# A change to a kernel

A Trainium2 kernel in Tile. Each change is traced through the code before it is run; then its result is given, and at the end why.

## The inputs

From the reference program:

~~~python
kernel_name = 'mk_adj_preln_d2_adj_1024_4aee23'
def setup_inputs(seed: int = 0):
    np.random.seed(seed)
    _w = jnp.asarray
    def _rec_inputs():
        import jax
        import jax.numpy as jnp
        _gk = jax.random.key(seed)
        x = -0.0003929 + 0.9999 * jax.random.normal(jax.random.fold_in(_gk, 1), (32, 512, 1024), jnp.float32)
        _a = jax.random.bernoulli(jax.random.fold_in(_gk, 2), 0.015625, (512, 512))
        _a = jnp.logical_or(_a, jnp.swapaxes(_a, -1, -2))
        _a = jnp.logical_or(_a, jnp.eye(512, dtype=bool))
        _af = _a.astype(jnp.float32)
        _af = _af * jax.random.uniform(jax.random.fold_in(_gk, 3), (512, 512), jnp.float32, 0.05, 0.198159)
        adj = _af
        return x, adj
    x, adj = _rec_inputs()
    def _L0_gnn_setup():
        import jax, jax.numpy as jnp
        import numpy as np
        NEG_SLOPE = 0.01
        key = jax.random.key(seed)
        k1, k2, k3, k4, k5 = jax.random.split(key, 5)
        B, C, N, O = (32, 512, 1024, 512)
        x = jax.random.normal(k1, (B, C, N), dtype=jnp.float32)
        wq = jax.random.normal(k2, (C,), dtype=jnp.float32) * (1.0 / np.sqrt(C))
        wk = jax.random.normal(k3, (C,), dtype=jnp.float32) * (1.0 / np.sqrt(C))
        wm = jax.random.normal(k4, (O, C), dtype=jnp.float32) * (1.0 / np.sqrt(C))
        bm = jax.random.normal(k5, (O,), dtype=jnp.float32) * 0.01
        return {'x': x, 'wq': wq, 'wk': wk, 'wm': wm, 'bm': bm}
    _L0_gnn_all = _L0_gnn_setup()
    _L0_gnn_in = {k: v for k, v in _L0_gnn_all.items() if k in ('wq', 'wk', 'bm', )}
    del _L0_gnn_all
    def _L1_gnn_setup():
        import jax, jax.numpy as jnp
        import numpy as np
        DIM = 199
        K_HOP = 3
        def _khop_support(n, k):
            A = np.eye(n, dtype=np.float64)
            idx = np.arange(n)
            A[idx, (idx + 1) % n] = 1.0
            A[(idx + 1) % n, idx] = 1.0
            S = np.linalg.matrix_power(A, k)
            return (S > 0).astype(np.float32)
        key = jax.random.key(seed)
        kx, kk = jax.random.split(key)
        batch, n, f = (256, DIM, 1024)
        x = jax.random.normal(kx, (batch, n, f), dtype=jnp.float32)
        support = jnp.asarray(_khop_support(n, K_HOP))
        limit = float(np.sqrt(6.0 / (n + n)))
        kernel = jax.random.uniform(kk, (n, n), minval=-limit, maxval=limit, dtype=jnp.float32)
        bias = jnp.zeros((f,), dtype=jnp.float32)
        return {'x': x, 'support': support, 'kernel': kernel, 'bias': bias}
    _L1_gnn_all = _L1_gnn_setup()
    _L1_gnn_in = {k: v for k, v in _L1_gnn_all.items() if k in ('bias', )}
    del _L1_gnn_all
    return {
        "x": x,
        "adj": adj,
        "L0_gnn_wq": _L0_gnn_in["wq"],
        "L0_gnn_wk": _L0_gnn_in["wk"],
        "L0_gnn_bm": _L0_gnn_in["bm"],
        "L1_gnn_bias": _L1_gnn_in["bias"],
    }
~~~

## The kernel

This version passes the check below.

~~~python
from contextlib import ExitStack
import concourse.bass as bass
import concourse.tile as tile
from concourse import mybir
from concourse.bass import ts
from concourse.masks import make_identity, make_lower_triangular, make_upper_triangular
from concourse._compat import with_exitstack
F32 = mybir.dt.float32
BF16 = mybir.dt.bfloat16
U32 = mybir.dt.uint32
AF = mybir.ActivationFunctionType
ALU = mybir.AluOpType
AX = mybir.AxisListType
P = 128
HALF = 512
SLOPE = 0.01
EPS = 1e-5
DATA = 126
PAIRS = 63
QUAD = 32
ROUND = 12582912.0
FAR = -1.0e30
ORDER = (4, 3, 5, 2, 6, 1, 7, 0, 8)
DONE = mybir.DependencyInfo(mybir.DependencyClass.Sync, mybir.DependencyReason.DATA)
@with_exitstack
def kernel_body(
    ctx: ExitStack,
    tc: tile.TileContext,
    x: bass.AP,
    adj: bass.AP,
    wq: bass.AP,
    wk: bass.AP,
    bm: bass.AP,
    bias: bass.AP,
    out: bass.AP,
):
    nc = tc.nc
    B, C, N = x.shape
    NC = C // P
    NN = N // P
    NH = N // HALF
    NB = N // DATA + 1
    NQ = N * QUAD // P
    W = C + 1
    HP = P // 2
    const = ctx.enter_context(tc.tile_pool(name="const", bufs=1))
    xp = ctx.enter_context(tc.tile_pool(name="xp", bufs=7))
    yp = ctx.enter_context(tc.tile_pool(name="yp", bufs=7))
    hp = ctx.enter_context(tc.tile_pool(name="hp", bufs=NC))
    vp = ctx.enter_context(tc.tile_pool(name="vp", bufs=6))
    vsp = ctx.enter_context(tc.tile_pool(name="vsp", bufs=5))
    tp = ctx.enter_context(tc.tile_pool(name="tp", bufs=3))
    gp = ctx.enter_context(tc.tile_pool(name="gp", bufs=4))
    wp = ctx.enter_context(tc.tile_pool(name="wp", bufs=1))
    sp = ctx.enter_context(tc.tile_pool(name="sp", bufs=2))
    dr = ctx.enter_context(tc.tile_pool(name="dr", bufs=1, space=bass.MemoryType.DRAM))
    ps = ctx.enter_context(tc.tile_pool(name="ps", bufs=2, space=bass.MemoryType.PSUM))
    ps_s = ctx.enter_context(tc.tile_pool(name="ps_s", bufs=1, space=bass.MemoryType.PSUM))
    adjn = gp.tile([P, NC, C], F32, tag="G", name="adjn")
    nc.sync.dma_start(adjn, adj.rearrange("(r p) c -> p r c", p=P))
    wqk = const.tile([P, NC, QUAD], F32, name="wqk")
    nc.vector.memset(wqk, 0.0)
    nc.scalar.dma_start(wqk[:, :, 0], wq.rearrange("(c p) -> p c", p=P))
    nc.scalar.dma_start(wqk[:, :, 1], wk.rearrange("(c p) -> p c", p=P))
    bm_sb = const.tile([P, NC], F32, name="bm_sb")
    nc.scalar.dma_start(bm_sb, bm.rearrange("(c p) -> p c", p=P))
    bias_sb = const.tile([P, N], F32, name="bias_sb")
    nc.scalar.dma_start(bias_sb, bias.partition_broadcast(P))
    ident = const.tile([P, P], F32, name="ident")
    make_identity(nc, ident)
    before = const.tile([P, P], F32, name="before")
    make_lower_triangular(nc, before, diag=False)
    low = const.tile([P, P], F32, name="low")
    make_lower_triangular(nc, low, diag=True)
    up = const.tile([P, P], F32, name="up")
    make_upper_triangular(nc, up, diag=False)
    mask_a = const.tile([P, HP], F32, name="mask_a")
    nc.vector.tensor_copy(mask_a[0:HP, :], before[0:HP, 0:HP])
    nc.vector.tensor_copy(mask_a[HP:P, :], low[HP:P, HP:P])
    mask_b = const.tile([P, HP], F32, name="mask_b")
    nc.vector.tensor_copy(mask_b[0:HP, :], up[0:HP, 0:HP])
    nc.vector.tensor_copy(mask_b[HP:P, :], up[HP:P, HP:P])
    nc.vector.memset(mask_b[:, 0:1], 1.0)
    ones = const.tile([P, P], F32, name="ones")
    nc.vector.memset(ones, 1.0)
    eps_sb = const.tile([P, 1], F32, name="eps_sb")
    nc.vector.memset(eps_sb, EPS)
    nbm = const.tile([P, NC], F32, name="nbm")
    nc.vector.tensor_scalar(nbm, bm_sb, -1.0, None, ALU.mult)
    vds = [dr.tile([NB * P, W], F32, name=f"vd_{i}") for i in range(2)]
    tds = [dr.tile([NB * HP, 3 * W], F32, name=f"td_{i}") for i in range(2)]
    qds = [dr.tile([P // QUAD, NQ], F32, name=f"qd_{i}") for i in range(2)]
    pad = vp.tile([P, W], F32, tag="v", name="pad")
    nc.vector.memset(pad, 0.0)
    nc.vector.memset(pad[:, C : C + 1], FAR)
    for i in range(2):
        for h in range(NB):
            nc.sync.dma_start(vds[i][ts(h, P), :], pad)
    wmT = const.tile([P, NC, C], F32, name="wmT")
    for c in range(NC):
        pt = ps.tile([P, HALF], F32, tag="mm", name=f"pt_{c}")
        for o in range(NC):
            nc.tensor.transpose(pt[:, ts(o, P)], adjn[:, o, ts(c, P)], ident)
        nc.vector.tensor_copy(wmT[:, c, :], pt)
    wsq = const.tile([P, NC, C], F32, name="wsq")
    nc.gpsimd.tensor_tensor(wsq, adjn, adjn, ALU.mult)
    steps = []
    def at(t, f, *args):
        steps.append((t, len(steps), f, args))
    class Batch:
        pass
    def load(s, c):
        t = xp.tile([P, N], F32, tag="x", name=f"x_{s.b}_{c}")
        nc.sync.dma_start(t, x[s.b, ts(c, P), :])
        s.x[c] = t
    def reload(s, c):
        t = yp.tile([P, N], F32, tag="y", name=f"y_{s.b}_{c}")
        nc.sync.dma_start(t, x[s.b, ts(c, P), :])
        s.x[c] = t
    def shift(s, c):
        nc.gpsimd.tensor_scalar(s.x[c], s.x[c], bm_sb[:, c : c + 1], 1.0, ALU.add, ALU.mult)
    def stats(s, layer, c):
        if c == 0:
            s.mv = sp.tile([P, NC, 2], F32, tag=f"mv{layer}", name=f"mv{layer}_{s.b}")
        st = sp.tile([P, NH, 6], F32, tag=f"st{layer}", name=f"st{layer}_{s.b}_{c}")
        for i in range(NH):
            nc.vector.bn_stats(st[:, i, :], s.x[c][:, ts(i, HALF)])
        nc.vector.bn_aggr(s.mv[:, c, :], st.rearrange("p i s -> p (i s)"))
    def norm(s, layer):
        std = sp.tile([P, NC], F32, tag=f"std{layer}", name=f"std{layer}_{s.b}")
        nc.scalar.activation(std, s.mv[:, :, 1], AF.Sqrt, bias=eps_sb)
        s.rstd = sp.tile([P, NC], F32, tag=f"rstd{layer}", name=f"rstd{layer}_{s.b}")
        nc.vector.reciprocal(s.rstd, std)
        s.nmr = sp.tile([P, NC], F32, tag=f"nmr{layer}", name=f"nmr{layer}_{s.b}")
        nc.vector.scalar_tensor_tensor(s.nmr, s.mv[:, :, 0], -1.0, s.rstd, ALU.mult, ALU.mult)
        s.h = []
    def relu(s, layer, c):
        h = s.x[c]
        if layer == 1:
            h = hp.tile([P, N], F32, tag="h", name=f"h_{s.b}_{c}")
        nc.scalar.activation(
            h, s.x[c], AF.Relu, bias=s.nmr[:, c : c + 1], scale=s.rstd[:, c : c + 1]
        )
        s.h.append(h)
        if layer == 1:
            nc.gpsimd.tensor_tensor(s.x[c], s.x[c], bias_sb, ALU.add)
    def scores(s):
        pq = ps_s.tile([P, NQ], F32, tag="small", name=f"pq_{s.b}")
        for c in range(NC):
            for g in range(P // QUAD):
                nc.tensor.matmul(
                    pq[ts(g, QUAD), :], wqk[:, c, :], s.h[c][:, ts(g, NQ)],
                    start=(c == 0), stop=(c == NC - 1),
                )
        s.qr = sp.tile([P, NQ], F32, tag="qr", name=f"qr_{s.b}", bufs=1)
        nc.vector.tensor_copy(s.qr, pq)
        qd = qds[s.b % 2]
        nc.sync.dma_start(qd, s.qr[0:P:QUAD, :])
        s.qrow = wp.tile([P, N], F32, tag="qrow", name=f"qrow_{s.b}")
        nc.sync.dma_start(s.qrow, qd.rearrange("g n -> (g n)").partition_broadcast(P))
    def columns(s):
        pr = ps_s.tile([P, NQ // P, P], F32, tag="small", name=f"pr_{s.b}")
        for i in range(NQ // P):
            nc.tensor.transpose(pr[:, i, :], s.qr[:, ts(i, P)], ident)
        s.qk = sp.tile([P, 2, NN], F32, tag="qk", name=f"qk_{s.b}")
        for t in range(2):
            nc.vector.tensor_copy(
                s.qk[:, t, :].rearrange("p (g i) -> p g i", i=NQ // P),
                pr.rearrange("p i (g r) -> p g i r", r=QUAD)[:, :, :, t],
            )
    def factors(s):
        qmax = sp.tile([P, 1], F32, tag="qmax", name=f"qmax_{s.b}")
        nc.vector.tensor_reduce(qmax, s.qrow, AX.X, ALU.max)
        s.nq = sp.tile([P, 2], F32, tag="nq", name=f"nq_{s.b}")
        nc.vector.tensor_scalar(s.nq[:, 0:1], qmax, -1.0, None, ALU.mult)
        nc.vector.tensor_scalar(s.nq[:, 1:2], qmax, -SLOPE, None, ALU.mult)
        s.top = sp.tile([P, NN], F32, tag="top", name=f"top_{s.b}")
        nc.vector.tensor_scalar(s.top, s.qk[:, 1, :], qmax, 0.0, ALU.add, ALU.max)
        s.B = sp.tile([P, NN], F32, tag="B", name=f"B_{s.b}", bufs=4)
        nc.scalar.activation(s.B, s.top, AF.Exp, scale=SLOPE - 1.0)
        s.cnt = sp.tile([P, 3, NN], F32, tag="cnt", name=f"cnt_{s.b}")
        s.sgn = sp.tile([P, NN], F32, tag="sgn", name=f"sgn_{s.b}")
    def rank(s, j):
        qc = s.qk[:, 0, j : j + 1]
        junk = wp.tile([P, N], BF16, tag="junk", name=f"junk_{s.b}_{j}")
        first = 0.0
        if j:
            nc.vector.tensor_scalar(
                junk[:, 0 : j * P], s.qrow[:, 0 : j * P], qc, None, ALU.is_le, ALU.add,
                accum_out=s.cnt[:, 0, j : j + 1],
            )
            first = s.cnt[:, 0, j : j + 1]
        nc.vector.tensor_scalar(
            junk[:, j * P :], s.qrow[:, j * P :], qc, first, ALU.is_lt, ALU.add,
            accum_out=s.cnt[:, 1, j : j + 1],
        )
        nc.vector.scalar_tensor_tensor(
            junk[:, ts(j, P)], s.qrow[:, ts(j, P)], qc, before, ALU.is_equal, ALU.mult,
            accum_out=s.cnt[:, 2, j : j + 1],
        )
    def lower(s, j):
        junk = wp.tile([P, N], BF16, tag="junk2", name=f"junk2_{s.b}_{j}")
        nc.scalar.activation(
            junk, s.qrow, AF.Sign, bias=s.qk[:, 1, j : j + 1], accum_out=s.sgn[:, j : j + 1]
        )
    def pairs(rk, name, s):
        n = rk.shape[1]
        pair = sp.tile([P, n], F32, tag=f"pair{name}", name=f"pair{name}_{s.b}")
        nc.vector.tensor_scalar(pair, rk, 0.5, -0.25, ALU.mult, ALU.add)
        nc.vector.tensor_scalar(pair, pair, ROUND, -ROUND, ALU.add, ALU.add)
        block = sp.tile([P, n], F32, tag=f"block{name}", name=f"block{name}_{s.b}")
        nc.vector.tensor_scalar(
            block, pair, 1.0 / PAIRS, 0.5 / PAIRS - 0.5, ALU.mult, ALU.add
        )
        nc.vector.tensor_scalar(block, block, ROUND, -ROUND, ALU.add, ALU.add)
        return pair, block
    def to_rows(s, i):
        n = NN // 2
        j = slice(i * n, i * n + n)
        rk = sp.tile([P, n], F32, tag="rk", name=f"rk_{s.b}_{i}")
        nc.vector.tensor_tensor(rk, s.cnt[:, 1, j], s.cnt[:, 2, j], ALU.add)
        pair, block = pairs(rk, "q", s)
        nc.vector.tensor_scalar(rk, rk, float(HP), 1.0, ALU.mult, ALU.add)
        nc.vector.scalar_tensor_tensor(rk, pair, 1.0 - P, rk, ALU.mult, ALU.add)
        s.idx[i] = sp.tile([P, n], U32, tag="idx", name=f"idx_{s.b}_{i}", bufs=4)
        nc.vector.scalar_tensor_tensor(s.idx[i], block, HP + 1.0, rk, ALU.mult, ALU.add)
    def from_rows(s):
        rk = sp.tile([P, NN], F32, tag="rk2", name=f"rk2_{s.b}")
        nc.vector.tensor_scalar(rk, s.sgn, -0.5, N / 2.0, ALU.mult, ALU.add)
        nc.vector.tensor_scalar(rk, rk, ROUND, -ROUND, ALU.add, ALU.add)
        pair, block = pairs(rk, "r", s)
        s.idg = sp.tile([P, NN], U32, tag="idg", name=f"idg_{s.b}", bufs=3)
        nc.vector.scalar_tensor_tensor(s.idg, pair, 1.0, block, ALU.add, ALU.add)
        nc.vector.scalar_tensor_tensor(rk, pair, -2.0, rk, ALU.mult, ALU.add)
        s.arg = sp.tile([P, 2, NN], F32, tag="arg", name=f"arg_{s.b}", bufs=3)
        nc.vector.tensor_scalar(s.arg[:, 0, :], rk, SLOPE - 1.0, 1.0, ALU.mult, ALU.add)
        nc.vector.tensor_tensor(rk, rk, s.top, ALU.mult)
        nc.vector.tensor_scalar(rk, rk, SLOPE - 1.0, None, ALU.mult)
        nc.vector.scalar_tensor_tensor(
            s.arg[:, 1, :], s.arg[:, 0, :], s.nq[:, 0:1], rk, ALU.mult, ALU.add
        )
    def value(s, j):
        pv = ps.tile([P, HALF], F32, tag="mm", name=f"pv_{s.b}_{j}")
        for c in range(NC):
            nc.tensor.matmul(
                pv, s.h[c][:, ts(j, P)], wmT[:, c, :], start=(c == 0), stop=(c == NC - 1)
            )
        s.pv[j] = pv
    def spread(s, j):
        v = vp.tile([P, W], F32, tag="v", name=f"v_{s.b}_{j}")
        nc.scalar.copy(v[:, 0:C], s.pv.pop(j))
        s.v[j] = v
    def scatter(s, j):
        v = s.v.pop(j)
        nc.gpsimd.tensor_copy(v[:, C:W], s.qk[:, 0, j : j + 1])
        i = nc.gpsimd.indirect_dma_start(
            vds[s.b % 2][:, :],
            bass.IndirectOffsetOnAxis(ap=s.idx[j // 4][:, j % 4 : j % 4 + 1], axis=0),
            v[:, :], None,
        )
        for k in s.sc:
            tc.declare_no_dep(
                i.ins, k, query=mybir.DependencyQuery.ANY_SYNC, reason="ranks differ, so rows do"
            )
        s.sc.append(i.ins)
    def fetch(s):
        for i in range(0, NB, 3):
            t = vsp.tile([P, 3, W], F32, tag="vs", name=f"vs_{s.b}_{i}")
            for n in range(3):
                h = ORDER[i + n]
                s.vs[h] = t[:, n, :]
                d = nc.sync.dma_start(t[:, n, :], vds[s.b % 2][ts(h, P), :])
                for k in s.sc:
                    tc.add_manual_dep(d.ins, k.name, DONE, reason="any of them may hold a row")
    def keep(s):
        td = tds[s.b % 2]
        for h in range(NB):
            nc.sync.dma_start(td[ts(h, HP), 2 * W :], s.vs[h][0:HP, :])
    def weights(s):
        q = sp.tile([P, 2, NB], F32, tag="q", name=f"q_{s.b}")
        for h in range(NB):
            nc.vector.tensor_copy(q[:, 0, h : h + 1], s.vs[h][:, C:W])
            nc.vector.tensor_copy(q[:, 1, NB - 1 - h : NB - h], s.vs[h][:, C:W])
        s.w = sp.tile([P, 2, NB], F32, tag="w", name=f"w_{s.b}")
        nc.scalar.activation(s.w[:, 0, :], q[:, 0, :], AF.Exp, bias=s.nq[:, 0:1])
        nc.scalar.activation(
            s.w[:, 1, :], q[:, 1, :], AF.Exp, bias=s.nq[:, 1:2], scale=SLOPE
        )
        e = sp.tile([P, 2, NB], F32, tag="e", name=f"e_{s.b}")
        nc.vector.memset(e, 0.0)
        for h in range(NB - 2, -1, -1):
            nc.vector.tensor_tensor(
                e[:, :, h : h + 1], e[:, :, h + 1 : h + 2], s.w[:, :, h + 1 : h + 2], ALU.add
            )
        pd = ps_s.tile([P, NB], F32, tag="small", name=f"pd_{s.b}")
        for k, mask in enumerate((mask_a, mask_b)):
            nc.tensor.matmul(pd[ts(k, HP), :], mask, s.w[:, k, :], start=True, stop=False)
            nc.tensor.matmul(
                pd[ts(k, HP), :], ones[:, 0:HP], e[:, k, :], start=False, stop=True
            )
        s.den = sp.tile([P, NB], F32, tag="den", name=f"den_{s.b}")
        nc.vector.tensor_copy(s.den, pd)
    def stationary(s, i):
        s.sm[i] = []
        for k, (mask, row) in enumerate(((mask_a, 0), (mask_b, HP))):
            m = sp.tile([P, HP], F32, tag="sm", name=f"sm_{s.b}_{i}_{k}", bufs=6)
            nc.vector.tensor_scalar(
                m, mask, s.w[:, k, NB - 1 - i : NB - i], ident[:, row : row + 1],
                ALU.mult, ALU.add,
            )
            s.sm[i].append(m)
    def scan(s, i):
        p = ps.tile([P, C], F32, tag="sc", name=f"sc_{s.b}_{i}", bufs=3)
        for k, h in enumerate((NB - 1 - i, i)):
            nc.tensor.matmul(
                p[ts(k, HP), :], s.sm[i][k], s.vs[h][:, 0:C], start=True, stop=True
            )
        s.sm.pop(i)
        s.pt[i] = p
    def sums(s, i):
        p = s.pt.pop(i)
        ha, hb = NB - 1 - i, i
        if i < NB - 1:
            nc.scalar.copy(s.vs[ha - 1][0:1, 0:C], p[0:1, :])
            nc.scalar.copy(s.vs[hb + 1][HP : HP + 1, 0:C], p[HP : HP + 1, :])
        t = tp.tile([P, W], F32, tag="t", name=f"t_{s.b}_{i}")
        nc.scalar.copy(t[:, 0:C], p)
        nc.vector.tensor_copy(t[:, C:W], s.den[:, ha : ha + 1])
        td = tds[s.b % 2]
        nc.sync.dma_start(td[ts(ha, HP), 0:W], t[0:HP, :])
        nc.sync.dma_start(td[ts(hb, HP), W : 2 * W], t[HP:P, :])
    def gather(s, j):
        if j % 2 == 0:
            s.g[j // 2] = gp.tile([P, 2, 3 * W], F32, tag="G", name=f"g_{s.b}_{j // 2}")
        nc.gpsimd.indirect_dma_start(
            s.g[j // 2][:, j % 2, :], None,
            tds[s.b % 2][:, :], bass.IndirectOffsetOnAxis(ap=s.idg[:, j : j + 1], axis=0),
        )
    def share(s, i):
        g = s.g[i]
        js = slice(2 * i, 2 * i + 2)
        cf = sp.tile([P, 3, 2], F32, tag="cf", name=f"cf_{s.b}_{i}")
        c = cf[:, 2, :]
        nc.vector.tensor_tensor(c, g[:, :, 3 * W - 1], s.arg[:, 0, js], ALU.mult)
        nc.vector.tensor_tensor(c, c, s.arg[:, 1, js], ALU.add)
        nc.scalar.activation(c, c, AF.Exp)
        den = sp.tile([P, 2], F32, tag="dn", name=f"dn_{s.b}_{i}")
        nc.vector.tensor_tensor(den, g[:, :, 2 * W - 1], s.B[:, js], ALU.mult)
        nc.vector.tensor_tensor(den, den, g[:, :, W - 1], ALU.add)
        nc.vector.tensor_tensor(den, den, c, ALU.add)
        nc.vector.reciprocal(cf[:, 0, :], den)
        nc.vector.tensor_tensor(cf[:, 1, :], cf[:, 0, :], s.B[:, js], ALU.mult)
        nc.vector.tensor_tensor(c, c, cf[:, 0, :], ALU.mult)
        for n in range(2):
            r = g[:, n, 0:C]
            nc.scalar.mul(r, r, cf[:, 0, n : n + 1])
            for k in (1, 2):
                nc.vector.scalar_tensor_tensor(
                    r, g[:, n, k * W : k * W + C], cf[:, k, n : n + 1], r, ALU.mult, ALU.add
                )
            s.r[2 * i + n] = r
    def turn(s, i, o):
        pt = ps.tile([P, HALF], F32, tag="tr", name=f"tr_{s.b}_{i}_{o}")
        for j in range(4):
            nc.tensor.transpose(pt[:, ts(j, P)], s.r[4 * i + j][:, ts(o, P)], ident)
        xh = s.x[o][:, ts(i, HALF)]
        nc.vector.scalar_tensor_tensor(xh, pt, nbm[:, o : o + 1], xh, ALU.max, ALU.add)
    def propagate(s, c, i):
        pg = ps.tile([P, HALF], F32, tag="mm", name=f"pg_{s.b}_{c}_{i}")
        for r in range(NC):
            nc.tensor.matmul(
                pg, wsq[:, r, ts(c, P)], s.h[r][:, ts(i, HALF)],
                start=(r == 0), stop=(r == NC - 1),
            )
        s.pg[c, i] = pg
    def finish(s, c, i):
        xh = s.x[c][:, ts(i, HALF)]
        nc.vector.tensor_tensor(xh, xh, s.pg.pop((c, i)), ALU.add)
        if i == NH - 1:
            nc.sync.dma_start(out[s.b, ts(c, P), :], s.x[c])
    T = 80.0
    for b in range(B):
        s = Batch()
        s.b, s.pv, s.v, s.sm, s.pt, s.g, s.r, s.pg = b, {}, {}, {}, {}, {}, {}, {}
        s.x, s.vs, s.idx, s.sc = {}, {}, {}, []
        t0 = b * T
        for c in range(NC):
            at(t0 + (0, 1, 2, 13)[c], load, s, c)
            at(t0 + 12 + 3.5 * c, stats, s, 0, c)
            at(t0 + 30 + 2.6 * c, relu, s, 0, c)
        at(t0 + 28, norm, s, 0)
        at(t0 + 42, scores, s)
        at(t0 + 45, columns, s)
        at(t0 + 60, factors, s)
        for j in range(NN):
            at(t0 + 61 + 4 * j, rank, s, j)
            at(t0 + 61 + 4 * j, lower, s, j)
            at(t0 + 54 + 4.4 * j, value, s, j)
            at(t0 + 58.5 + 4.4 * j, spread, s, j)
            at(t0 + (80 if j < 4 else 92) + 1.6 * j, scatter, s, j)
        at(t0 + 77.5, to_rows, s, 0)
        at(t0 + 93.5, to_rows, s, 1)
        at(t0 + 95, from_rows, s)
        at(t0 + 144, fetch, s)
        at(t0 + 174, weights, s)
        at(t0 + 174, keep, s)
        for i in range(NB):
            at(t0 + 176 + 8 * i, stationary, s, i)
            at(t0 + 180 + 8 * i, scan, s, i)
            at(t0 + 182 + 8 * i, sums, s, i)
        for j in range(NN):
            at(t0 + 254 + 1.6 * j, gather, s, j)
        for c in range(NC):
            at(t0 + 250 + 5 * c, reload, s, c)
            at(t0 + 269 + 3 * c, shift, s, c)
        for i in range(4):
            at(t0 + 277 + 5 * i, share, s, i)
        for i in range(2):
            for o in range(NC):
                at(t0 + 286 + 10 * i + 1.5 * o, turn, s, i, o)
        for c in range(NC):
            at(t0 + 299 + 2.5 * c, stats, s, 1, c)
            at(t0 + 312 + 2.6 * c, relu, s, 1, c)
        at(t0 + 310, norm, s, 1)
        for c in range(NC):
            for i in range(NH):
                u = 2 * c + i
                at(t0 + 324 + 4.4 * u, propagate, s, c, i)
                at(t0 + 328 + 4.4 * u, finish, s, c, i)
    steps.sort(key=lambda e: e[:2])
    with tc.manual_schedule():
        for _, _, f, args in steps:
            f(*args)
_INS = ["x", "adj", "L0_gnn_wq", "L0_gnn_wk", "L0_gnn_bm", "L1_gnn_bias"]
def kernel(**inputs):
    import numpy as _np
    import concourse.bacc as _bacc
    import concourse.tile as _tile
    from concourse import mybir as _mybir
    from concourse.bass_utils import run_bass_kernel_spmd as _run
    nc = _bacc.Bacc("TRN2", target_bir_lowering=False, num_devices=1)
    arrays, args = {}, []
    for name in _INS:
        a = _np.ascontiguousarray(inputs[name])
        arrays[f"in_{name}_dram"] = a
        args.append(
            nc.dram_tensor(f"in_{name}_dram", a.shape, _mybir.dt.from_np(a.dtype), kind="ExternalInput").ap()
        )
    shape = inputs["x"].shape
    args.append(nc.dram_tensor("out_0_dram", shape, _mybir.dt.float32, kind="ExternalOutput").ap())
    with _tile.TileContext(nc) as tc:
        kernel_body(tc, *args)
    r = _run(nc, [arrays], core_ids=[0])
    return r.results[0]["out_0_dram"]
~~~

## The check

Each version is built for the chip and then run in the instruction-level simulator with its race detector on. The run must end, and the outputs must be finite and agree with the reference within bounds. A version can fail by a data race, a semaphore race, a deadlock, NaN or inf, wrong values, a read of memory that it has not written, or a refusal by the build. The simulator fills memory that was never written with NaN and refuses most reads of bytes that still belong to an earlier tile. Tile gives a tile its slot at its first write; tiles of one tag take their slots in the order in which the code first writes them, while other ready work may be reordered; a deadlock over slots is found when the kernel is built.

## Change 1, to the kernel above

~~~diff
--- before.py
+++ after.py
@@ -50,7 +50,7 @@
     vp = ctx.enter_context(tc.tile_pool(name="vp", bufs=6))
     vsp = ctx.enter_context(tc.tile_pool(name="vsp", bufs=5))
     tp = ctx.enter_context(tc.tile_pool(name="tp", bufs=3))
-    gp = ctx.enter_context(tc.tile_pool(name="gp", bufs=4))
+    gp = ctx.enter_context(tc.tile_pool(name="gp", bufs=1))
     wp = ctx.enter_context(tc.tile_pool(name="wp", bufs=1))
     sp = ctx.enter_context(tc.tile_pool(name="sp", bufs=2))
     dr = ctx.enter_context(tc.tile_pool(name="dr", bufs=1, space=bass.MemoryType.DRAM))
@@ -127,10 +127,11 @@
             nc.vector.bn_stats(st[:, i, :], s.x[c][:, ts(i, HALF)])
         nc.vector.bn_aggr(s.mv[:, c, :], st.rearrange("p i s -> p (i s)"))
     def norm(s, layer):
-        std = sp.tile([P, NC], F32, tag=f"std{layer}", name=f"std{layer}_{s.b}")
-        nc.scalar.activation(std, s.mv[:, :, 1], AF.Sqrt, bias=eps_sb)
+        s.std = sp.tile([P, NC], F32, tag=f"std{layer}", name=f"std{layer}_{s.b}")
+        nc.scalar.activation(s.std, s.mv[:, :, 1], AF.Sqrt, bias=eps_sb)
+    def slopes(s, layer):
         s.rstd = sp.tile([P, NC], F32, tag=f"rstd{layer}", name=f"rstd{layer}_{s.b}")
-        nc.vector.reciprocal(s.rstd, std)
+        nc.vector.reciprocal(s.rstd, s.std)
         s.nmr = sp.tile([P, NC], F32, tag=f"nmr{layer}", name=f"nmr{layer}_{s.b}")
         nc.vector.scalar_tensor_tensor(s.nmr, s.mv[:, :, 0], -1.0, s.rstd, ALU.mult, ALU.mult)
         s.h = []
@@ -304,9 +305,9 @@
         s.sm[i] = []
         for k, (mask, row) in enumerate(((mask_a, 0), (mask_b, HP))):
             m = sp.tile([P, HP], F32, tag="sm", name=f"sm_{s.b}_{i}_{k}", bufs=6)
-            nc.vector.tensor_scalar(
-                m, mask, s.w[:, k, NB - 1 - i : NB - i], ident[:, row : row + 1],
-                ALU.mult, ALU.add,
+            nc.scalar.activation(
+                m, mask, AF.Identity, bias=ident[:, row : row + 1],
+                scale=s.w[:, k, NB - 1 - i : NB - i],
             )
             s.sm[i].append(m)
     def scan(s, i):
@@ -330,39 +331,38 @@
         nc.sync.dma_start(td[ts(ha, HP), 0:W], t[0:HP, :])
         nc.sync.dma_start(td[ts(hb, HP), W : 2 * W], t[HP:P, :])
     def gather(s, j):
-        if j % 2 == 0:
-            s.g[j // 2] = gp.tile([P, 2, 3 * W], F32, tag="G", name=f"g_{s.b}_{j // 2}")
+        if j == 0:
+            s.g = gp.tile([P, NN, 3 * W], F32, tag="G", name=f"g_{s.b}")
         nc.gpsimd.indirect_dma_start(
-            s.g[j // 2][:, j % 2, :], None,
+            s.g[:, j, :], None,
             tds[s.b % 2][:, :], bass.IndirectOffsetOnAxis(ap=s.idg[:, j : j + 1], axis=0),
         )
-    def share(s, i):
-        g = s.g[i]
-        js = slice(2 * i, 2 * i + 2)
-        cf = sp.tile([P, 3, 2], F32, tag="cf", name=f"cf_{s.b}_{i}")
-        c = cf[:, 2, :]
-        nc.vector.tensor_tensor(c, g[:, :, 3 * W - 1], s.arg[:, 0, js], ALU.mult)
-        nc.vector.tensor_tensor(c, c, s.arg[:, 1, js], ALU.add)
+    def excess(s):
+        s.cf = sp.tile([P, 3, NN], F32, tag="cf", name=f"cf_{s.b}")
+        c = s.cf[:, 2, :]
+        nc.vector.tensor_tensor(c, s.g[:, :, 3 * W - 1], s.arg[:, 0, :], ALU.mult)
+        nc.vector.tensor_tensor(c, c, s.arg[:, 1, :], ALU.add)
         nc.scalar.activation(c, c, AF.Exp)
-        den = sp.tile([P, 2], F32, tag="dn", name=f"dn_{s.b}_{i}")
-        nc.vector.tensor_tensor(den, g[:, :, 2 * W - 1], s.B[:, js], ALU.mult)
+    def divide(s):
+        g, cf = s.g, s.cf
+        den = sp.tile([P, NN], F32, tag="dn", name=f"dn_{s.b}")
+        nc.vector.tensor_tensor(den, g[:, :, 2 * W - 1], s.B, ALU.mult)
         nc.vector.tensor_tensor(den, den, g[:, :, W - 1], ALU.add)
-        nc.vector.tensor_tensor(den, den, c, ALU.add)
+        nc.vector.tensor_tensor(den, den, cf[:, 2, :], ALU.add)
         nc.vector.reciprocal(cf[:, 0, :], den)
-        nc.vector.tensor_tensor(cf[:, 1, :], cf[:, 0, :], s.B[:, js], ALU.mult)
-        nc.vector.tensor_tensor(c, c, cf[:, 0, :], ALU.mult)
-        for n in range(2):
-            r = g[:, n, 0:C]
-            nc.scalar.mul(r, r, cf[:, 0, n : n + 1])
-            for k in (1, 2):
-                nc.vector.scalar_tensor_tensor(
-                    r, g[:, n, k * W : k * W + C], cf[:, k, n : n + 1], r, ALU.mult, ALU.add
-                )
-            s.r[2 * i + n] = r
+        nc.vector.tensor_tensor(cf[:, 1, :], cf[:, 0, :], s.B, ALU.mult)
+        nc.vector.tensor_tensor(cf[:, 2, :], cf[:, 0, :], cf[:, 2, :], ALU.mult)
+    def combine(s, j):
+        r = s.g[:, j, 0:C]
+        nc.scalar.mul(r, r, s.cf[:, 0, j : j + 1])
+        for k in (1, 2):
+            nc.vector.scalar_tensor_tensor(
+                r, s.g[:, j, k * W : k * W + C], s.cf[:, k, j : j + 1], r, ALU.mult, ALU.add
+            )
     def turn(s, i, o):
         pt = ps.tile([P, HALF], F32, tag="tr", name=f"tr_{s.b}_{i}_{o}")
         for j in range(4):
-            nc.tensor.transpose(pt[:, ts(j, P)], s.r[4 * i + j][:, ts(o, P)], ident)
+            nc.tensor.transpose(pt[:, ts(j, P)], s.g[:, 4 * i + j, ts(o, P)], ident)
         xh = s.x[o][:, ts(i, HALF)]
         nc.vector.scalar_tensor_tensor(xh, pt, nbm[:, o : o + 1], xh, ALU.max, ALU.add)
     def propagate(s, c, i):
@@ -381,52 +381,56 @@
     T = 80.0
     for b in range(B):
         s = Batch()
-        s.b, s.pv, s.v, s.sm, s.pt, s.g, s.r, s.pg = b, {}, {}, {}, {}, {}, {}, {}
+        s.b, s.pv, s.v, s.sm, s.pt, s.pg = b, {}, {}, {}, {}, {}
         s.x, s.vs, s.idx, s.sc = {}, {}, {}, []
         t0 = b * T
         for c in range(NC):
-            at(t0 + (0, 1, 2, 13)[c], load, s, c)
-            at(t0 + 12 + 3.5 * c, stats, s, 0, c)
-            at(t0 + 30 + 2.6 * c, relu, s, 0, c)
-        at(t0 + 28, norm, s, 0)
-        at(t0 + 42, scores, s)
-        at(t0 + 45, columns, s)
-        at(t0 + 60, factors, s)
+            at(t0 + (-4, -3, -2, 12)[c], load, s, c)
+            at(t0 + (10, 13, 16, 24)[c], stats, s, 0, c)
+            at(t0 + 34 + 2.6 * c, relu, s, 0, c)
+        at(t0 + 29, norm, s, 0)
+        at(t0 + 33, slopes, s, 0)
+        at(t0 + 46, scores, s)
+        at(t0 + 49, columns, s)
+        at(t0 + 64, factors, s)
         for j in range(NN):
-            at(t0 + 61 + 4 * j, rank, s, j)
-            at(t0 + 61 + 4 * j, lower, s, j)
+            at(t0 + 65 + 3.5 * j, rank, s, j)
+            at(t0 + 65 + 3.5 * j, lower, s, j)
             at(t0 + 54 + 4.4 * j, value, s, j)
             at(t0 + 58.5 + 4.4 * j, spread, s, j)
-            at(t0 + (80 if j < 4 else 92) + 1.6 * j, scatter, s, j)
-        at(t0 + 77.5, to_rows, s, 0)
+            at(t0 + (82 if j < 4 else 92) + 1.6 * j, scatter, s, j)
+        at(t0 + 79.5, to_rows, s, 0)
         at(t0 + 93.5, to_rows, s, 1)
         at(t0 + 95, from_rows, s)
-        at(t0 + 144, fetch, s)
-        at(t0 + 174, weights, s)
-        at(t0 + 174, keep, s)
+        at(t0 + 120, fetch, s)
+        at(t0 + 158, weights, s)
+        at(t0 + 158, keep, s)
         for i in range(NB):
-            at(t0 + 176 + 8 * i, stationary, s, i)
-            at(t0 + 180 + 8 * i, scan, s, i)
-            at(t0 + 182 + 8 * i, sums, s, i)
+            at(t0 + 162 + 8 * i, stationary, s, i)
+            at(t0 + 168 + 8 * i, scan, s, i)
+            at(t0 + 170 + 8 * i, sums, s, i)
         for j in range(NN):
-            at(t0 + 254 + 1.6 * j, gather, s, j)
-        for c in range(NC):
-            at(t0 + 250 + 5 * c, reload, s, c)
-            at(t0 + 269 + 3 * c, shift, s, c)
-        for i in range(4):
-            at(t0 + 277 + 5 * i, share, s, i)
+            at(t0 + 242 + 1.6 * j, gather, s, j)
+        for c in range(NC):
+            at(t0 + 230 + 3 * c, reload, s, c)
+            at(t0 + 256 + 2 * c, shift, s, c)
+        at(t0 + 280, excess, s)
+        at(t0 + 283, divide, s)
+        for j in range(NN):
+            at(t0 + 284 + 2.5 * j, combine, s, j)
         for i in range(2):
             for o in range(NC):
-                at(t0 + 286 + 10 * i + 1.5 * o, turn, s, i, o)
-        for c in range(NC):
-            at(t0 + 299 + 2.5 * c, stats, s, 1, c)
-            at(t0 + 312 + 2.6 * c, relu, s, 1, c)
-        at(t0 + 310, norm, s, 1)
+                at(t0 + 295 + 10 * i + 1.5 * o, turn, s, i, o)
+        for c in range(NC):
+            at(t0 + 307 + 2.5 * c, stats, s, 1, c)
+            at(t0 + 322 + 2.6 * c, relu, s, 1, c)
+        at(t0 + 317, norm, s, 1)
+        at(t0 + 321, slopes, s, 1)
         for c in range(NC):
             for i in range(NH):
                 u = 2 * c + i
-                at(t0 + 324 + 4.4 * u, propagate, s, c, i)
-                at(t0 + 328 + 4.4 * u, finish, s, c, i)
+                at(t0 + 333 + 4.4 * u, propagate, s, c, i)
+                at(t0 + 337.5 + 4.4 * u, finish, s, c, i)
     steps.sort(key=lambda e: e[:2])
     with tc.manual_schedule():
         for _, _, f, args in steps:
~~~

### Trace

1. The diff, hunk by hunk.
 - `gp` goes from `bufs=4` to `bufs=1`; tag "G" holds `adjn` and the gathered rows.
 - `norm` splits into `norm` (writes `s.std`) and `slopes` (writes `s.rstd`, `s.nmr`, clears `s.h`).
 - `stationary` moves from `nc.vector.tensor_scalar` to `nc.scalar.activation(... AF.Identity ...)`, tag "sm", 6 slots.
 - `gather` fills one tile `[P, NN, 3*W]`; `share` becomes `excess`, `divide`, `combine`; "cf" and "dn" widen to NN columns. `turn` reads `s.g[:, 4*i+j, ...]`.
 - The step times change for nearly all functions: load, stats, fetch (144 to 120), weights, scans, reload (250+5c to 230+3c), shift, turn, relu, propagate and finish. `xp` 7, `yp` 7, `vp` 6, `vsp` 5, `tp` 3 and all PSUM pools keep their sizes.

2. Space of "G". Before: 4 slots of 2*1539*4 = 12312 bytes, 49248 in all. After: one slot of 8*1539*4 = 49248 bytes. `adjn` needs 4*512*4 = 8192 and fits. "cf" grows from 24 to 96 bytes, and "dn" from 8 to 32. Growth is negligible.

3. Can one G slot serve each batch? `g_b` is first written at t0+242 and last read by `turn(1,3)` at t0+295+10+4.5 = t0+309.5. `g_{b+1}` is first written at t0+322. `adjn` is read only in the prologue by the transposes and `wsq`. Each release is issued before the next first write; this closes on `at(t0 + 242 + 1.6 * j, gather, s, j)`.

4. Does every new name exist when read? `norm` at 29, `slopes` at 33, first `relu` at 34; in layer 1, 317, 321, 322. `s.h = []` at 321 comes after `value`'s last read at 84.8 and before `propagate` at 333; the last `relu` is at 329.8. `excess` at 280 follows the last `gather` at 253.2, `divide` is at 283, and `combine` runs at 284, 286.5, ..., 301.5. `turn(0,*)` starts at 295 after combine 3 (291.5), and `turn(1,*)` at 305 after combine 7 (301.5). The column `cf[:, 2, :]` is exp(c), is added to `den`, then is multiplied by the reciprocal in place: same arithmetic as before. Names and values hold.

5. `stationary` on the scalar engine. The Trainium skill's ScalarE page gives `func(scale * in + bias)` with per-partition pointer operands, so `mask * w + ident` is kept. The output `m` and both `[P,1]` operands are in SBUF. `s.w` is written at 158 and the first `stationary` is at 162. Tag "sm": two tiles per i, read at 168+8i, next two written at 170+8i; six slots suffice.

6. "x" tag, 7 slots. `x_{b+1}` loads at t0+76, 77, 78 make seven live; the fourth at t0+92 needs an `x_b` tile, last read by `value(7)` at t0+84.8. Free in time. Stats at 10, 13, 16, 24 follow loads at -4, -3, -2, 12.

7. "v" tag, 6 slots. `spread(6)` at 84.9 needs `v_0`, scattered at 82; `spread(7)` at 89.3 needs `v_1`, scattered at 83.6. `to_rows(0)` at 79.5 follows rank 3 at 75.5, and `to_rows(1)` at 93.5 follows rank 7 at 89.5. Holds.

8. PSUM "mm", 2 slots. `value` runs to phase 84.8 and its spreads to 89.3. An earlier batch's propagates take phases 93 to 123.8, with the last finish at 128.3, and the next value is at 134. Inside each run, the item two ahead is issued 8.8 later, after the reader at +4.5. No overflow.

9. `arg` and `idg`, 3 slots: `arg_b` is read at t0+280 and `arg_{b+3}` written at t0+335. `B`, 4 slots, also holds. `nq_b` is read at t0+158 and `nq_{b+2}` written at t0+224. All close.

10. "vs" tag, 5 slots, three tiles per batch. `fetch` of b+1 is now at t0+200. Batch b holds three slots, so the new batch takes two, and its third tile needs one of batch b's. The earliest to die holds h = 4, 3, 5. `for k, h in enumerate((NB - 1 - i, i))` at i = 5 reads h = 3 and 5 in `scan` at t0+168+40 = t0+208. So that first write is placed before the last read of the tile whose slot it needs. In the old times these were 224 against 220. Is it a cycle on the engines?

11. `scan(5)` needs `sums(4)`'s `nc.scalar.copy` into vs[3] and vs[5] (202), `stationary(5)` (202), and an "sc" slot. `sums(4)`'s `t` tile needs `t_1`, whose stores were issued on sync at t0+178, ahead of the fetch. No producer of `scan(5)` visible here sits behind the blocked fetch on sync. So by itself this is a stall if the builder lets a first write wait for a later-placed release, and a deadlock if it does not; the printed lines do not settle which.

12. "y" tag, 7 slots, four tiles per batch. `at(t0 + 230 + 3 * c, reload, s, c)` puts b+1's reloads at t0+310, 313, 316, 319. Which `y_b` tiles are dead by then? `s.x[c]` is the y tile, read and written by `turn`, `stats`, `relu`, and lastly by `finish`. `finish(0,1)` has u = 1: t0+337.5+4.4 = t0+341.9. The others end at 350.7, 359.5 and 368.3. Batch b-1's last finish was at t0+288.3, so its four slots are free and already counted.

13. At t0+319, live tiles are `y_b_0..3` and `y_{b+1}_0..2`: seven of seven. `y_{b+1}_3` needs a slot, and the first to come back is `y_b_0`. With b = 0: `reload(1,3)` at 319 against `finish(0,1)` of batch 0 at 341.9. The old times were 345 against 332.4, so that order was the right way round.

14. Can that wait be met from behind? The last access of `y_0_0` is `nc.sync.dma_start(out[s.b, ts(c, P), :], s.x[c])`, on the sync queue. The blocked instruction is `nc.sync.dma_start(t, x[s.b, ts(c, P), :])` in `reload`, also on sync and placed earlier. The Trainium skill's DMA page says that semaphore waits happen on the issuing sequencer before dispatch, so the later store cannot be issued past it. The reload waits for the store to free the slot, and the store waits behind the reload.

15. Could a reordering by the builder rescue this? The steps are emitted inside `with tc.manual_schedule():` after `steps.sort(...)`, which points to the written order being kept. The three earlier `y_{b+1}` tiles cannot free a slot either: their last use is 80 units after batch b's. The cycle stands in the written order.

16. Weighing. Arithmetic, operands, G slot, x, v and PSUM tags hold. Two tags are now asked for slots too early. "vs" at t = 200 may only stall, or be the first refused. "y" at t = 319 is a closed cycle on the sync queue between `reload(1,3)` and batch 0's first output store. Either one ends as a slot deadlock, most likely reported at the build.

Verdict before the run: it deadlocks (chance of passing: 6 in 100).

### Result

The version deadlocked.

~~~text
DeadlockException: Deadlock detected!
Tile y_1_3_1654 (needed by I-1655, InstDMACopy from kernel.py::118) is waiting for a slot of tag 'y' of pool 'yp' (bufs=7); all of that tag's slots are held by y_0_0_987, y_0_1_1005, y_0_2_1018, y_0_3_1081, y_1_0_1550, y_1_1_1572, y_1_2_1589.
Tile pg_0_2_0_1905 (needed by I-1906, InstMatmult from kernel.py::371) is waiting for a slot of tag 'mm' of pool 'ps' (bufs=2); all of that tag's slots are held by pg_0_1_0_1867, pg_0_1_1_1897.
If the tiles on a line above must be live at the same time, raise bufs= for their tag or give some of them another tag.
  line 455, in kernel: with _tile.TileContext(nc) as tc:
~~~

## Trying a fix

Steps 12 to 14 found it: `y_1_3` is `reload(1,3)` at 319, and `y_0_0` among the seven holders awaits its store at 341.9. The `pg_0_2_0` line likely follows through batch 4's blocked load and `stats`. The fourth reload needs a place after that store; its `shift` must follow.

~~~diff
--- before.py
+++ after.py
@@ -413,6 +413,6 @@
             at(t0 + 242 + 1.6 * j, gather, s, j)
         for c in range(NC):
-            at(t0 + 230 + 3 * c, reload, s, c)
-            at(t0 + 256 + 2 * c, shift, s, c)
+            at(t0 + (230, 233, 236, 264)[c], reload, s, c)
+            at(t0 + (256, 258, 260, 270)[c], shift, s, c)
         at(t0 + 280, excess, s)
         at(t0 + 283, divide, s)
~~~

The next batch's fourth reload moves to t0+344, after the store at 341.9, so sync issues the store first. Three early reloads and four older tiles fill exactly seven slots. `shift` at 270 follows its reload and precedes `turn(0,3)` at 299.5. No space is added. The remaining risk is the "vs" wait at 200, 280, 360: the first two lie before the reported block and are not named, and `scan(5)` needs nothing behind it on sync. Chance of passing: 83 in 100.

The patched version passed the check.

The run confirms the order over "y": with the fourth reload after `finish(0,1)`, all batches pass, and the "vs" requests do not deadlock. The patch cures the fault for the check; it was not run on a chip. It gives up the early place of the fourth reload and moves its `shift` from 262 to 270. The three other reloads keep theirs. The new `shift` time was not tested alone.

## Why change 1 failed

The rule is that a tile takes its slot at its first write, and that inside `with tc.manual_schedule():` a queue keeps its written order: there a transfer that waits for a slot holds back the store that would free it, where that store comes later on the same queue. The first part is stated with the check; the second rests on `with tc.manual_schedule():` keeping the written order, as step 15 inferred.

Before the change, the same fourth reload stood at 345, after that store at 332.4.

On a chip. The build stops while the instructions are being ordered, so no program exists and nothing reaches a chip.

The trace in hindsight. The verdict before the run was right. Steps 12 to 14 decided it, and they hold.

Step 16 is too strong where it says "Either one ends as a slot deadlock": that is true of `y` and not of `vs`. Step 8's count of the `mm` times stands; the `mm` wait in the message likely follows from the blocked queue, a link that the trace did not draw.

Step 11 left the `vs` tag open. The patched version keeps `bufs=5` and `at(t0 + 120, fetch, s)`, so it has that early request at 200, before `scan(5)` at 208, and it is no deadlock. Step 15 inferred the kept order from the name `manual_schedule()`; the results agree.

To carry over. When a change moves a tile's first write earlier or its last use later, count the live tiles of that tag at each first write, and check whether the release that a full tag needs is issued behind the waiting instruction on the same queue, or depends on something that is.
